# A change to a kernel

A Trainium2 kernel in Tile. Each change is traced through the code before it is run; then its result is given, and at the end why.

## The inputs

From the reference program:

~~~python
kernel_name = 'mk_xattn_ffn_d4_seqx_r4_a3c9ac'
~~~

The reference program's inputs, by name, type and shape:

~~~text
x: float32 [1, 2048, 256]
ctx_768: float32 [1, 1601, 192]
mask_BxS2_bf1: bool [1, 1601]
L0_xattn_Wq: float32 [256, 256]
L0_xattn_bq: float32 [256]
L0_xattn_Wkv: float32 [512, 192]
L0_xattn_bkv: float32 [512]
L0_xattn_Wo: float32 [256, 256]
L0_xattn_bo: float32 [256]
L0_ffn_gate_weight: float32 [16, 256]
L0_ffn_expert_up: float32 [16, 256, 128]
L0_ffn_expert_down: float32 [16, 128, 256]
L0_ffn_shared_up: float32 [256, 512]
L0_ffn_shared_down: float32 [512, 256]
L1_xattn_wq: float32 [256, 256]
L1_xattn_bq: float32 [256]
L1_xattn_wk: float32 [192, 256]
L1_xattn_bk: float32 [256]
L1_xattn_wv: float32 [192, 256]
L1_xattn_bv: float32 [256]
L1_xattn_wo: float32 [256, 256]
L1_xattn_bo: float32 [256]
L1_ffn_router_w: float32 [8, 256]
L1_ffn_w1: float32 [8, 1024, 256]
L1_ffn_b1: float32 [8, 1024]
L1_ffn_w2: float32 [8, 256, 1024]
L1_ffn_b2: float32 [8, 256]
L2_xattn_Wq: float32 [256, 256]
L2_xattn_bq: float32 [256]
L2_xattn_Wk: float32 [256, 192]
L2_xattn_bk: float32 [256]
L2_xattn_Wv: float32 [256, 192]
L2_xattn_bv: float32 [256]
L2_xattn_Wo: float32 [256, 256]
L2_xattn_bo: float32 [256]
L2_ffn_Wg: float32 [256, 8]
L2_ffn_bg: float32 [8]
L2_ffn_We: float32 [8, 256, 256]
L2_ffn_be: float32 [8, 256]
L3_xattn_Wq: float32 [256, 256]
L3_xattn_Wk: float32 [192, 256]
L3_xattn_Wv: float32 [192, 256]
L3_xattn_Wo: float32 [256, 256]
L3_ffn_router_w: float32 [256, 16]
L3_ffn_router_b: float32 [16]
L3_ffn_w_gate: float32 [16, 256, 352]
L3_ffn_w_up: float32 [16, 256, 352]
L3_ffn_w_down: float32 [16, 352, 256]
L3_ffn_sw_gate: float32 [256, 352]
L3_ffn_sw_up: float32 [256, 352]
L3_ffn_sw_down: float32 [352, 256]
~~~

## The kernel

This version passes the check below. Parts that the changes do not touch are left out, as marked.

~~~python
import math
from contextlib import ExitStack
import numpy as np
import concourse.bass as bass
import concourse.tile as tile
from concourse import mybir
from concourse.masks import make_identity
from concourse._compat import with_exitstack
F32 = mybir.dt.float32
I32 = mybir.dt.int32
U32 = mybir.dt.uint32
U8 = mybir.dt.uint8
AF = mybir.ActivationFunctionType
ALU = mybir.AluOpType
AX = mybir.AxisListType
P = 128
T = 2048
D = 256
DC = 192
M = 1601
NB = 4
BT = T // NB
NT = BT // P
NCH = (M + P - 1) // P
NG = 4
KB = [0, 512, 1024, 1536, 1601]
KEYB = [0, 401, 801, 1201, 1601]
NU = 13
LN_EPS = 1e-5
BIG = 2.0**100
CAP = 320
E3 = 16
F3 = 352
class Layer:
    def __init__(self, n, heads, biased, masked, fused_kv):
        self.n, self.H, self.biased, self.masked, self.fused = n, heads, biased, masked, fused_kv
        self.d = D // heads
        self.J = heads // NG
        self.S = P // self.J
        self.up = [g % 2 * self.d if self.J == 2 else 0 for g in range(NG)]
        self.steps = 1 if self.J == 4 else 2
        self.scale = 1.0 / math.sqrt(self.d)
LAYERS = [
# ... lines 44 to 49 left out
def block_stack(ctx: ExitStack, tc: tile.TileContext, I: dict, out: bass.AP):
    nc = tc.nc
    ctx.enter_context(nc.allow_non_contiguous_dma(reason="small padded loads"))
    const = ctx.enter_context(tc.tile_pool(name="const", bufs=1))
    big = ctx.enter_context(tc.tile_pool(name="big", bufs=1))
    wp = ctx.enter_context(tc.tile_pool(name="wp", bufs=1))
    act = ctx.enter_context(tc.tile_pool(name="act", bufs=2))
    small = ctx.enter_context(tc.tile_pool(name="small", bufs=2))
    ps = ctx.enter_context(tc.tile_pool(name="ps", bufs=1, space=bass.MemoryType.PSUM))
    dram = ctx.enter_context(tc.tile_pool(name="dram", bufs=1, space=bass.MemoryType.DRAM))
    def ps_one(name="ps_m"):
        return ps.tile([P, 512], F32, tag="m", bufs=7, name=name)
    def ps_acc():
        return ps.tile([P, 512], F32, tag="acc", bufs=1, name="ps_acc")
    ps_misc = ps_one
    x = []
    for b in range(NB):
        xb = big.tile([P, NT, D], F32, tag=f"x{b}", name=f"x{b}")
        nc.sync.dma_start(xb, I["x"][b * BT : (b + 1) * BT, :].rearrange("(t p) d -> p t d", p=P))
        x.append(xb)
    ctxT = big.tile([P, 2, M], F32, tag="ctxT", name="ctxT")
    nc.sync.dma_start(ctxT[:, 0, :], I["ctxT"][0:P, :])
# ... lines 72 to 74 left out
    ident = const.tile([P, P], F32, name="ident")
    make_identity(nc, ident)
    iota_i = const.tile([P, 16], I32, name="iota_i")
    nc.gpsimd.iota(iota_i, pattern=[[1, 16]], base=0, channel_multiplier=0)
    iota_e = const.tile([P, 16], F32, name="iota_e")
    nc.vector.tensor_copy(iota_e, iota_i)
    ones = const.tile([P, P], F32, name="ones")
    nc.vector.memset(ones, 1.0)
    upper = const.tile([P, P], F32, name="upper")
# ... lines 84 to 86 left out
    neg_half = const.tile([P, NT], F32, name="neg_half")
    nc.vector.memset(neg_half, -0.5)
    mcol8 = const.tile([P, NCH], U8, name="mcol8")
    nc.sync.dma_start(mcol8, I["mask_col"])
    mcol = const.tile([P, NCH], F32, name="mcol")
    nc.vector.tensor_scalar(mcol, mcol8, -1.0, BIG, ALU.add, ALU.mult)
    def load_attention(L):
        n, d, S, J, H = L.n, L.d, L.S, L.J, L.H
        W = {}
        wq_raw = wp.tile([P, 2, D], F32, tag="wq_raw", name=f"wq_raw{n}")
        nc.sync.dma_start(wq_raw, I[f"wq{n}"])
        wq = wp.tile([P, 2, H * S], F32, tag="wq", name=f"wq{n}")
# ... lines 99 to 101 left out
        for g in range(NG):
            hs, up = slice(g * J, (g + 1) * J), L.up[g]
            nc.gpsimd.tensor_copy(wqv[:, :, hs, up : up + d], wqr[:, :, hs])
        W["q"] = wq
        kw = 2 * D if L.fused else D
        wk_raw = wp.tile([P, 2, kw], F32, tag="wk_raw", name=f"wk_raw{n}")
        nc.sync.dma_start(wk_raw[:, 0, :], I[f"wk{n}"][0:P, :])
        nc.sync.dma_start(wk_raw[0 : DC - P, 1, :], I[f"wk{n}"][P:DC, :])
        if L.biased:
            nc.sync.dma_start(wk_raw[DC - P : C2, 1, :], I[f"bk{n}"])
        else:
            nc.vector.memset(wk_raw[DC - P : C2, 1, :], 0.0)
        if L.fused:
            kv = wk_raw.rearrange("p c (h two e) -> p c h two e", two=2, e=d)
            k_src, v_src = kv[:, :, :, 0, :], kv[:, :, :, 1, :]
        else:
            wv_raw = wp.tile([P, 2, D], F32, tag="wv_raw", name=f"wv_raw{n}")
            nc.sync.dma_start(wv_raw[:, 0, :], I[f"wv{n}"][0:P, :])
            nc.sync.dma_start(wv_raw[0 : DC - P, 1, :], I[f"wv{n}"][P:DC, :])
            if L.biased:
                nc.sync.dma_start(wv_raw[DC - P : C2, 1, :], I[f"bv{n}"])
            else:
                nc.vector.memset(wv_raw[DC - P : C2, 1, :], 0.0)
            k_src = wk_raw.rearrange("p c (h e) -> p c h e", e=d)
            v_src = wv_raw.rearrange("p c (h e) -> p c h e", e=d)
        W["v"] = v_src
        wk = wp.tile([P, 2, H * S], F32, tag="wk", name=f"wk{n}")
# ... lines 129 to 132 left out
        for g in range(NG):
            hs, up = slice(g * J, (g + 1) * J), L.up[g]
            nc.gpsimd.tensor_copy(wkv[:, 0, hs, up : up + d], k_src[:, 0, hs])
            nc.gpsimd.tensor_copy(wkv[0:C2, 1, hs, up : up + d], k_src[0:C2, 1, hs])
        W["k"] = wk
        if L.masked:
            mk = wp.tile([1, J, S], F32, tag="mk", name=f"mk{n}")
            nc.vector.memset(mk, 0.0)
            nc.vector.memset(mk[:, :, d + 1 : d + 2], 1.0)
            mrow8 = wp.tile([1, M], U8, tag="wB", bufs=2, name="mrow8")
            nc.sync.dma_start(mrow8, I["mask_row"])
            mrow = wp.tile([1, M], F32, tag="wA", bufs=2, name="mrow")
            nc.vector.tensor_scalar(mrow, mrow8, -1.0, BIG, ALU.add, ALU.mult)
            W["mk"], W["mrow"] = mk, mrow
        bq = wp.tile([P, NG], F32, tag="bq", name=f"bq{n}")
        nc.vector.memset(bq, 0.0)
        if L.biased:
            for j in range(J):
                if J == 4:
                    nc.sync.dma_start(bq[j * S : j * S + d, :], I[f"bq{n}"][j])
                else:
                    for g in range(NG):
                        at = j * S + L.up[g]
                        nc.sync.dma_start(bq[at : at + d, g : g + 1], I[f"bq{n}"][j, :, g : g + 1])
        if L.masked:
            row = small.tile([P, 1], F32, tag="row", name="row")
            nc.vector.tensor_reduce(
                row, ident.rearrange("p (j s) -> p s j", s=S)[:, d + 1, :], AX.X, ALU.add
            )
            nc.vector.tensor_copy(bq, row.to_broadcast([P, NG]))
        else:
            nc.vector.tensor_scalar(bq, bq, L.scale, None, ALU.mult)
        W["bq"] = bq
        wo = wp.tile([P, 2, D], F32, tag="wo", name=f"wo{n}")
        nc.sync.dma_start(wo, I[f"wo{n}"])
        W["o"] = wo
        if L.biased:
            bo1 = act.tile([1, D], F32, tag="mp", name=f"bo1_{n}")
            nc.sync.dma_start(bo1, I[f"bo{n}"])
            bo = wp.tile([P, D], F32, tag="bo", name=f"bo{n}")
# ... lines 173 to 175 left out
    def keys_values(L, W):
        n, d, S, J, H = L.n, L.d, L.S, L.J, L.H
        kT = big.tile([P, NG, M], F32, tag="kT", name=f"kT{n}")
        i = 0
        for g in range(NG):
            for lo, hi in zip(KEYB[:-1], KEYB[1:]):
                pk = ps_one()
                o = pk[:, 0 : hi - lo]
                nc.tensor.matmul(
                    o, W["k"][0:C1, 0, g * P : (g + 1) * P], ctxT[0:C1, 0, lo:hi], start=True, stop=False
                )
                nc.tensor.matmul(
                    o, W["k"][0:C2, 1, g * P : (g + 1) * P], ctxT[0:C2, 1, lo:hi],
                    start=False, stop=not L.masked,
                )
                if L.masked:
                    nc.tensor.matmul(
                        o, W["mk"].rearrange("o j s -> o (j s)"), W["mrow"][:, lo:hi], start=False, stop=True
                    )
                (nc.vector.tensor_copy if i % 2 else nc.scalar.copy)(kT[:, g, lo:hi], o)
                i += 1
        vw = H * (d + 1)
        V = big.tile([P, NCH, vw + S - d - 1], F32, tag="V", name=f"V{n}")
        nc.gpsimd.memset(V, 1.0)
        for c in range(NCH):
            cw = min(P, M - c * P)
            pv = ps_one()
            o = pv[0:cw, 0:D]
            nc.tensor.matmul(
                o, ctxT[0:C1, 0, c * P : c * P + cw], W["v"][0:C1, 0], start=True, stop=False
            )
            nc.tensor.matmul(
                o, ctxT[0:C2, 1, c * P : c * P + cw], W["v"][0:C2, 1], start=False, stop=True
            )
            (nc.vector.tensor_copy if c % 2 else nc.scalar.copy)(
                V[0:cw, c, 0:vw].rearrange("p (h e) -> p h e", e=d + 1)[:, :, 0:d],
                o.rearrange("p (h e) -> p h e", e=d),
            )
        return kT, V
    def project_queries(L, W, xnT, g):
        pq = ps_misc()
        for c in range(2):
            nc.tensor.matmul(
                pq, W["q"][:, c, g * P : (g + 1) * P], xnT[:, c, :], start=(c == 0), stop=(c == 1)
            )
        q1 = act.tile([P, BT], F32, tag="q", bufs=5, name="q1")
        nc.scalar.activation(q1, pq, AF.Identity, bias=W["bq"][:, g : g + 1], scale=L.scale)
        mx = small.tile([P, NT, L.J, len(KB) - 1], F32, tag="mx", name="mx")
        return q1, mx
    def max_unit(L, kT, q1, mx, g, j, u):
        at = j * L.S + L.up[g]
        rows = slice(at, at + 32)
        pm = ps_one()
        if u < NU - 1:
            t, kb = divmod(u, 3)
            nc.tensor.matmul(
                pm, q1[rows, t * P : (t + 1) * P], kT[rows, g, KB[kb] : KB[kb + 1]], start=True, stop=True
            )
            nc.vector.tensor_reduce(mx[:, t, j, kb : kb + 1], pm, AX.X, ALU.max)
            return
        w = KB[4] - KB[3]
        for t in range(NT):
            nc.tensor.matmul(
                pm[:, t * w : (t + 1) * w],
                q1[rows, t * P : (t + 1) * P],
                kT[rows, g, KB[3] : KB[4]],
                start=True,
                stop=True,
            )
        nc.vector.tensor_reduce(
            mx[:, :, j, 3:4], pm[:, 0 : NT * w].rearrange("p (t w) -> p t w", w=w), AX.X, ALU.max
        )
    def max_rows(L, mx, g):
        d, S = L.d, L.S
        mp = act.tile([P, NT, P], F32, tag="mp", name="mp")
        mpv = mp.rearrange("p t (j s) -> p t j s", s=S)
        nc.gpsimd.memset(mp, 0.0)
        if L.masked:
            nc.gpsimd.memset(mpv[:, :, :, d + 1 : d + 2], -1.0)
        at = d if L.up[g] == 0 else 0
        nc.vector.tensor_reduce(mpv[:, :, :, at : at + 1], mx, AX.X, ALU.max)
        return mp
    def with_maxima(q1, mp):
        pt = ps_misc()
        for t in range(NT):
            nc.tensor.transpose(pt[:, t * P : (t + 1) * P], mp[:, t, :], ident)
        nc.vector.tensor_tensor(q1, pt, q1, ALU.add)
        return q1
    def score(L, kT, q2, g, c, j, e):
        S = L.S
        cw = min(P, M - c * P)
        sp = ps_one("ps_s")[0:cw]
        nc.tensor.matmul(
            sp,
            kT[j * S : (j + 1) * S, g, c * P : c * P + cw],
            q2[j * S : (j + 1) * S, :],
            start=True,
            stop=True,
        )
        if L.masked:
            nc.scalar.activation(e[0:cw], sp, AF.Exp, bias=mcol[0:cw, c : c + 1])
        else:
            nc.scalar.activation(e[0:cw], sp, AF.Exp)
    def values(L, V, acc, es, g, c):
        d, S, J = L.d, L.S, L.J
        cw = min(P, M - c * P)
        for j in range(J):
            h = g * J + j
            nc.tensor.matmul(
                acc[j * S : (j + 1) * S, :],
                V[0:cw, c, h * (d + 1) : h * (d + 1) + S],
                es[j // 2][0:cw, j % 2, :],
                start=(c == 0),
                stop=(c == NCH - 1),
            )
    def normalise(L, a, g, o_tok):
        d, S, J = L.d, L.S, L.J
        pt = ps_misc()
        for t in range(NT):
            nc.tensor.transpose(pt[:, t * P : (t + 1) * P], a[:, t * P : (t + 1) * P], ident)
        ptv = pt.rearrange("p (t j s) -> p t j s", t=NT, s=S)
        rec = small.tile([P, NT, J, 1], F32, tag="rec", name="rec")
# ... lines 298 to 304 left out
    def outputs_T(o_tok):
        oT = act.tile([P, 2, BT], F32, tag="o_tok", bufs=2, name="oT")
        for c in range(2):
            pt = ps_misc()
            for t in range(NT):
                nc.tensor.transpose(pt[:, t * P : (t + 1) * P], o_tok[:, t, c * P : (c + 1) * P], ident)
            nc.scalar.copy(oT[:, c, :], pt)
        return oT
    def project(W, b, oT):
        for t in range(0, NT, 2):
            po = ps_misc()
            for tt in range(2):
                for c in range(2):
                    nc.tensor.matmul(
                        po[:, tt * D : (tt + 1) * D],
                        oT[:, c, (t + tt) * P : (t + tt + 1) * P],
                        W["o"][:, c, :],
                        start=(c == 0),
                        stop=(c == 1),
                    )
            xs = x[b][:, t : t + 2, :].rearrange("p t d -> p (t d)")
            nc.vector.tensor_tensor(xs, po, xs, ALU.add)
    def norm_rows(b):
        st = small.tile([P, NT, 6], F32, tag="st", name="st")
        mv = small.tile([P, NT, 2], F32, tag="mv", name="mv")
        for t in range(NT):
            nc.vector.bn_stats(st[:, t, :], x[b][:, t, :])
            nc.vector.bn_aggr(mv[:, t, :], st[:, t, :])
        ve = small.tile([P, NT], F32, tag="ve", name="ve")
        nc.vector.tensor_scalar(ve, mv[:, :, 1], LN_EPS, None, ALU.add)
        rs = small.tile([P, NT], F32, tag="rs", name="rs")
        nc.gpsimd.tensor_tensor(rs, ve, neg_half, ALU.pow)
        xn = act.tile([P, NT, D], F32, tag="xn", bufs=1, name="xn")
        for t in range(NT):
            nc.vector.tensor_scalar(
                xn[:, t, :], x[b][:, t, :], mv[:, t, 0:1], rs[:, t : t + 1], ALU.subtract, ALU.mult
            )
        return xn
    def norm_T(xn):
        xnT = act.tile([P, 2, BT], F32, tag="xnT", bufs=5, name="xnT")
        for c in range(2):
            pt = ps_misc()
            for t in range(NT):
                nc.tensor.transpose(pt[:, t * P : (t + 1) * P], xn[:, t, c * P : (c + 1) * P], ident)
            nc.scalar.copy(xnT[:, c, :], pt)
        return xnT
    ORDER = {
        4: "M0 S M2 S M3 S M1 P S S M2 S S M3 M0 P M1 S".split(),
        2: "M0 P P S S M2 M3 S M1 S".split(),
    }
    LEAD = {4: 8, 2: 15}
    def attention(L, W, kT, V, after):
        J = L.J
        steps = [(b, g) for b in range(NB) for g in range(NG)]
        nstep = len(steps)
        job = L.steps
        xn, xnT, q1s, q2s, accs, es, o_toks, tails = {}, {}, {}, {}, {}, {}, {}, {}
        stream = []
        m_first, m_last, p_last = {}, {}, {}
        ns, npv, nm = 0, 0, [0, 0, 0, 0]
        period = -LEAD[J]
        while npv < nstep * NCH:
            for k, tok in enumerate(ORDER[J]):
                slot = 2 * period + (2 * k >= len(ORDER[J]))
                if tok[0] == "M":
                    r = int(tok[1])
                    k, u = divmod(nm[r], NU)
                    if k * job < nstep:
                        i, j = (k, r) if J == 4 else (2 * k + r % 2, r // 2)
                        stream.append((slot, "M", i, j, u))
                        m_first.setdefault(i, slot)
                        m_last[i] = slot
                        nm[r] += 1
                elif period >= 0 and tok == "S" and ns < nstep * NCH * J:
                    n, j = divmod(ns, J)
                    stream.append((slot, "S", n // NCH, j, n % NCH))
                    ns += 1
                elif period >= 0 and tok == "P" and npv < nstep * NCH and (npv + 1) * J <= ns:
                    stream.append((slot, "P", npv // NCH, 0, npv % NCH))
                    p_last[npv // NCH] = slot
                    npv += 1
            period += 1
        begin, end = stream[0][0], stream[-1][0]
        agenda = {}
        def at(slot, f, *args):
            agenda.setdefault(max(slot, begin), []).append(lambda: f(*args))
        def rows(b):
            xn[b] = norm_rows(b)
            if L.biased:
                nc.gpsimd.tensor_tensor(
                    x[b], x[b], W["bo"].unsqueeze(1).to_broadcast([P, NT, D]), ALU.add
                )
        def rows_T(b):
            xnT[b] = norm_T(xn.pop(b))
        def begin_queries(i):
            b, g = steps[i]
            q1s[i] = project_queries(L, W, xnT[b], g)
        def end_queries(i):
            tails[i] = max_rows(L, q1s[i][1], steps[i][1])
        def end_queries_T(i):
            q2s[i] = with_maxima(q1s[i][0], tails.pop(i))
        def copy_out(i):
            a = act.tile([P, BT], F32, tag="a", bufs=1, name="a")
            nc.scalar.copy(a, accs.pop(i))
            tails[i] = a
        def divide(i):
            b, g = steps[i]
            if g == 0:
                o_toks[b] = act.tile([P, NT, D], F32, tag="o_tok", bufs=2, name="o_tok")
            normalise(L, tails.pop(i), g, o_toks[b])
        def turn(b):
            o_toks[b] = outputs_T(o_toks[b])
        def project_out(b):
            project(W, b, o_toks.pop(b))
        for i, (b, g) in enumerate(steps):
            if g == 0:
                at(m_first[i] - 7, rows, b)
                at(m_first[i] - 4, rows_T, b)
            at(m_first[i] - 1 - (i % job == 0), begin_queries, i)
            at(m_last[i] + 1, end_queries, i)
            at(m_last[i] + 2 + i % job, end_queries_T, i)
            at(p_last[i] + 2, divide, i)
            if g == NG - 1:
                at(p_last[i] + 3, turn, b)
                at(p_last[i] + 4, project_out, b)
                for k, f in enumerate(after(b)):
                    at(p_last[i] + 6 + 2 * k, f)
        pos = 0
        for slot in range(begin, max(end, *agenda) + 1):
            for f in agenda.pop(slot, ()):
                f()
            while pos < len(stream) and stream[pos][0] == slot:
                _, what, i, j, n = stream[pos]
                pos += 1
                g = steps[i][1]
                if what == "M":
                    max_unit(L, kT, *q1s[i], g, j, n)
                elif what == "S":
                    if j % 2 == 0:
                        es.setdefault((i, n), []).append(work("e"))
                    score(L, kT, q2s[i], g, n, j, es[i, n][j // 2][:, j % 2, :])
                else:
                    if n == 0:
                        accs[i] = ps_acc()
                    values(L, V, accs[i], es.pop((i, n)), g, n)
                    if n == NCH - 1:
                        copy_out(i)
    def bc(ap, n):
        return ap.unsqueeze(1).to_broadcast([P, n, ap.shape[-1]])
    def logits(xnT, wr, E):
        pl = ps_misc()
        o = pl[:, 0 : NT * E].rearrange("p (t e) -> p t e", e=E)
        for t in range(NT):
            for c in range(2):
                nc.tensor.matmul(
                    o[:, t, :], xnT[:, c, t * P : (t + 1) * P], wr[:, c, :], start=(c == 0), stop=(c == 1)
                )
        return o
    def top(vals):
        m8 = small.tile([P, NT, 8], F32, tag="m8", name="m8")
        i8 = small.tile([P, NT, 8], U32, tag="i8", name="i8")
        for t in range(NT):
            nc.vector.max(m8[:, t, :], vals[:, t, :])
            nc.vector.max_index(i8[:, t, :], m8[:, t, :], vals[:, t, :])
        i8f = small.tile([P, NT, 8], F32, tag="i8f", name="i8f")
        nc.vector.tensor_copy(i8f, i8)
        return m8, i8f
    def onehot(dst, i8f, k, E):
        nc.vector.tensor_tensor(
            dst, bc(iota_e[:, 0:E], NT), i8f[:, :, k : k + 1].to_broadcast([P, NT, E]), ALU.is_equal
        )
    def tmp(shape, tag):
        return small.tile([P, *shape], F32, tag=tag, name=tag)
    def softmax_rows(lg, E):
        mxr = tmp([NT, 1], "sm_m")
        nc.vector.tensor_reduce(mxr, lg, AX.X, ALU.max)
        e = tmp([NT, E], "r1")
        nc.vector.tensor_tensor(e, lg, mxr.to_broadcast([P, NT, E]), ALU.subtract)
        nc.scalar.activation(e, e, AF.Exp)
        s = tmp([NT, 1], "sm_s")
        nc.vector.tensor_reduce(s, e, AX.X, ALU.add)
        nc.vector.reciprocal(s, s)
        nc.vector.tensor_tensor(e, e, s.to_broadcast([P, NT, E]), ALU.mult)
        return e
    def two_hot(cw, i8f, w, E):
        o0, o1 = tmp([NT, E], "r2"), tmp([NT, E], "r3")
        for k, o in ((0, o0), (1, o1)):
            onehot(o, i8f, k, E)
            nc.vector.tensor_tensor(o, o, w[:, :, k : k + 1].to_broadcast([P, NT, E]), ALU.mult)
        nc.vector.tensor_tensor(cw, o0, o1, ALU.add)
    def weights_tile(b, E):
        return small.tile([P, NT, E], F32, tag=f"cw{b}", bufs=1, name=f"cw{b}")
    def route0(b, xnT, wr):
        E = 16
# ... lines 499 to 501 left out
        hi, lo = tmp([16, 2], "hi0"), tmp([16, 2], "lo0")
        nc.vector.tensor_tensor(hi, s4[:, :, 0:2], s4[:, :, 2:4], ALU.max)
        nc.vector.tensor_tensor(lo, s4[:, :, 0:2], s4[:, :, 2:4], ALU.min)
        a, c = tmp([16, 1], "a0"), tmp([16, 1], "c0")
        nc.vector.tensor_tensor(a, hi[:, :, 0:1], hi[:, :, 1:2], ALU.min)
        nc.vector.tensor_tensor(c, lo[:, :, 0:1], lo[:, :, 1:2], ALU.max)
        nc.vector.tensor_tensor(a, a, c, ALU.max)
        nc.vector.tensor_tensor(c, hi[:, :, 0:1], hi[:, :, 1:2], ALU.max)
        gs = tmp([NT, 8], "gs0")
        nc.vector.memset(gs, -1.0)
# ... lines 512 to 517 left out
        _, gi = top(gs)
# ... lines 519 to 529 left out
        _, ei = top(masked)
# ... lines 531 to 536 left out
        s = tmp([NT, 1], "s0")
        nc.vector.tensor_reduce(s, sel, AX.X, ALU.add)
        nc.vector.tensor_scalar(s, s, 1e-20, None, ALU.add)
        nc.vector.reciprocal(s, s)
# ... lines 541 to 545 left out
    def route1(b, xnT, wr):
        E = 8
# ... lines 548 to 573 left out
    def add_biases(b, cw, be, E):
        for t in range(NT):
            pt = ps_misc()
            nc.tensor.transpose(pt[0:E, 0:P], cw[:, t, :], ident)
            cT = tmp([P], "cT")
            nc.vector.tensor_copy(cT[0:E, :], pt[0:E, 0:P])
            po = ps_misc()
            nc.tensor.matmul(po[:, 0:D], cT[0:E, :], be, start=True, stop=True)
            nc.vector.tensor_tensor(x[b][:, t, :], po[:, 0:D], x[b][:, t, :], ALU.add)
    def row_bias(name, E):
        r1 = wp.tile([1, 16], F32, tag="rb1", name="rb1")
        nc.sync.dma_start(r1[:, 0:E], I[name])
        rb = wp.tile([P, 16], F32, tag="rb", name="rb")
        nc.gpsimd.partition_broadcast(rb[:, 0:E], r1[:, 0:E])
        return rb[:, 0:E]
    def router_weights(name, E):
        wr = wp.tile([P, 2, 16], F32, tag="wr", name="wr")
        nc.sync.dma_start(wr[:, :, 0:E], I[name])
        return wr[:, :, 0:E]
    def wa(shape, name):
        return wp.tile([P, *shape], F32, tag="wA", bufs=2, name=name)
    def wb(shape, name):
        return wp.tile([P, *shape], F32, tag="wB", bufs=2, name=name)
    def work(name):
        return act.tile([P, 2, BT], F32, tag="work", bufs=6, name=name)
    def ffn0(xnT):
        E = 16
# ... lines 601 to 603 left out
        def hidden(b, u0, u1):
            h = work("h")
            for i, u in enumerate((u0, u1)):
                pu = ps_one("ps_h")
                for c in range(2):
                    nc.tensor.matmul(pu, u(c), xnT[b][:, c, :], start=(c == 0), stop=(c == 1))
                nc.scalar.activation(h[:, i, :], pu, AF.Silu)
            return h
        for b in range(NB):
# ... lines 613 to 620 left out
            for t in range(0, NT, 2):
                pd = ps_one()
                for tt in range(2):
                    for f in range(4):
                        nc.tensor.matmul(
                            pd[:, tt * D : (tt + 1) * D],
                            hs[f // 2][:, f % 2, (t + tt) * P : (t + tt + 1) * P],
# ... lines 628 to 659 left out
    def ffn1(xnT):
        E, F = 8, 1024
        b1 = wp.tile([P, E, F // P], F32, tag="b1", name="b1")
        nc.sync.dma_start(b1, I["b1"])
        b2 = wp.tile([E, D], F32, tag="be", name="b2")
# ... lines 665 to 702 left out
    def ffn2(xnT):
        E = 8
        be = wp.tile([E, D], F32, tag="be", name="be")
# ... lines 706 to 732 left out
    FC = [(0, P), (P, 2 * P), (2 * P, F3)]
    SC = [(0, P), (P, 2 * P), (2 * P, CAP)]
    def ffn3(xnT, chosen, xn_dram):
        NTT = NB * NT
        TW = E3 * len(SC)
        table = dram.tile([P * TW, 1], I32, name="table")
        zero = const.tile([P, TW], I32, name="zero")
        nc.vector.memset(zero, 0)
        nc.sync.dma_start(table.rearrange("(p c) o -> p (c o)", p=P), zero)
        ids = const.tile([P, NTT], I32, name="ids")
        nc.gpsimd.iota(ids, pattern=[[P, NTT]], base=0, channel_multiplier=1)
        oh, idx, w = chosen
        both = act.tile([P, NTT, E3], F32, tag="mp", name="both")
# ... lines 746 to 750 left out
        base = act.tile([P, NTT, E3], F32, tag="mp", name="base")
# ... lines 752 to 756 left out
        before = act.tile([P, NTT, E3], F32, tag="mp", name="before")
# ... lines 758 to 760 left out
        def s16(name):
            return small.tile([P, NTT], F32, tag=name, bufs=1, name=name)
        prod = act.tile([P, NTT, E3], F32, tag="mp", name="prod")
        wk, rows = [], []
        for k in range(2):
# ... lines 766 to 768 left out
            within = s16(f"within{k}")
            nc.vector.tensor_scalar(within, pos, float(CAP), None, ALU.is_lt)
            wt = s16(f"wt{k}")
            nc.vector.tensor_tensor(wt, w[k], within, ALU.mult)
            wk.append(wt)
            c1, c2 = s16("c1"), s16("c2")
            nc.vector.tensor_scalar(c1, pos, float(P), None, ALU.is_ge)
            nc.vector.tensor_scalar(c2, pos, float(2 * P), None, ALU.is_ge)
            nc.vector.tensor_tensor(c1, c1, c2, ALU.add)
            at = s16(f"at{k}")
            nc.vector.tensor_scalar(at, c1, 1.0 - P * TW, None, ALU.mult)
            nc.vector.scalar_tensor_tensor(at, pos, float(TW), at, ALU.mult, ALU.add)
            nc.vector.scalar_tensor_tensor(at, idx[k], float(len(SC)), at, ALU.mult, ALU.add)
            past = s16("past")
            nc.vector.tensor_scalar(past, within, -1e6, 1e6, ALU.mult, ALU.add)
            nc.vector.tensor_tensor(at, at, within, ALU.mult)
            nc.vector.tensor_tensor(at, at, past, ALU.add)
            at_u = small.tile([P, NTT], U32, tag=f"at_u{k}", bufs=1, name=f"at_u{k}")
            nc.vector.tensor_copy(at_u, at)
            for t in range(NTT):
                nc.gpsimd.indirect_dma_start(
# ... lines 790 to 796 left out
            row = s16(f"row{k}")
            nc.vector.tensor_scalar(row, pos, float(CAP - 1), None, ALU.min)
            nc.vector.scalar_tensor_tensor(row, idx[k], float(CAP), row, ALU.mult, ALU.add)
            row_u = small.tile([P, NTT], U32, tag=f"row_u{k}", bufs=1, name=f"row_u{k}")
            nc.vector.tensor_copy(row_u, row)
            rows.append(row_u)
        slots = small.tile([P, E3, len(SC)], U32, tag="slots", bufs=1, name="slots")
        nc.sync.dma_start(
# ... lines 805 to 807 left out
        def load_mlp(src, e=None):
            def pick(name):
                return I[name] if e is None else I[name][:, e]
            gu, dn = wa([2, 2, F3], "gu"), wb([3, D], "dn3")
            nc.sync.dma_start(gu[:, 0], pick(f"{src}_gate"))
            nc.sync.dma_start(gu[:, 1], pick(f"{src}_up"))
            nc.sync.dma_start(dn[:, 0:2], pick(f"{src}_down"))
            nc.sync.dma_start(dn[0 : F3 - 2 * P, 2], pick(f"{src}_down_tail"))
            return gu, dn
        def mlp_hidden(gu, xT, n):
            hs = []
            h = None
            for f, (lo, hi) in enumerate(FC):
                fw = hi - lo
                pg = [ps_one("ps_h") for i in range(2)]
                for i in range(2):
                    for c in range(2):
                        nc.tensor.matmul(
                            pg[i][0:fw, 0:n], gu[:, i, c, lo:hi], xT[:, c, 0:n], start=(c == 0), stop=(c == 1)
                        )
                sg = act.tile([P, BT], F32, tag="q", bufs=5, name="sg")
                nc.scalar.activation(sg[0:fw, 0:n], pg[0][0:fw, 0:n], AF.Silu)
                if f % 2 == 0:
                    h = work("h3")
                nc.vector.tensor_tensor(h[0:fw, f % 2, 0:n], pg[1][0:fw, 0:n], sg[0:fw, 0:n], ALU.mult)
                hs.append(h[0:fw, f % 2, :])
            return hs
        gu, dn = load_mlp("sw")
        for b in range(NB):
            hs = mlp_hidden(gu, xnT[b], BT)
            for t in range(0, NT, 2):
                pd = ps_one()
                for tt in range(2):
                    for f, (lo, hi) in enumerate(FC):
                        nc.tensor.matmul(
                            pd[:, tt * D : (tt + 1) * D],
                            hs[f][:, (t + tt) * P : (t + tt + 1) * P],
                            dn[0 : hi - lo, f, :],
                            start=(f == 0),
                            stop=(f == len(FC) - 1),
                        )
                xs = x[b][:, t : t + 2, :].rearrange("p t d -> p (t d)")
                nc.vector.tensor_tensor(xs, pd, xs, ALU.add)
        ys_dram = dram.tile([E3 * CAP, D], F32, name="ys")
        for e in range(E3):
            gu, dn = load_mlp("w", e)
            xg = act.tile([P, len(SC), D], F32, tag="work", bufs=6, name="xg")
            for s, (lo, hi) in enumerate(SC):
                nc.gpsimd.indirect_dma_start(
                    out=xg[0 : hi - lo, s, :],
# ... lines 858 to 861 left out
            xT = act.tile([P, 2, CAP], F32, tag="work", bufs=6, name="xT")
            for c in range(2):
                pt = ps_misc()
                for s, (lo, hi) in enumerate(SC):
                    nc.tensor.transpose(
                        pt[:, lo:hi], xg[0 : hi - lo, s, c * P : (c + 1) * P], ident[0 : hi - lo, 0 : hi - lo]
                    )
                nc.scalar.copy(xT[:, c, :], pt[:, 0:CAP])
            hs = mlp_hidden(gu, xT, CAP)
            ys = act.tile([P, len(SC), D], F32, tag="o_tok", bufs=2, name="ys_sb")
            for s, (lo, hi) in enumerate(SC):
                pd = ps_one()
                for f, (flo, fhi) in enumerate(FC):
                    nc.tensor.matmul(
                        pd[0 : hi - lo, 0:D],
                        hs[f][:, lo:hi],
                        dn[0 : fhi - flo, f, :],
                        start=(f == 0),
                        stop=(f == len(FC) - 1),
                    )
                nc.vector.tensor_copy(ys[0 : hi - lo, s, :], pd[0 : hi - lo, 0:D])
                nc.sync.dma_start(ys_dram[e * CAP + lo : e * CAP + hi, :], ys[0 : hi - lo, s, :])
        for b in range(NB):
            for t in range(NT):
                y = act.tile([P, 2, D], F32, tag="q", bufs=5, name="y")
                for k in range(2):
                    tt = b * NT + t
                    nc.gpsimd.indirect_dma_start(
                        out=y[:, k, :],
                        out_offset=None,
                        in_=ys_dram,
                        in_offset=bass.IndirectOffsetOnAxis(ap=rows[k][:, tt : tt + 1], axis=0),
                    )
                    nc.vector.scalar_tensor_tensor(
# ... lines 896 to 900 left out
    W = load_attention(LAYERS[0])
    kT, V = keys_values(LAYERS[0], W)
    xn_dram = dram.tile([T, D], F32, name="xn_dram")
    for L in LAYERS:
        n = L.n
        if n == 0:
            wr = router_weights("gate0", 16)
        elif n == 1:
            wr = router_weights("router1", 8)
        elif n == 2:
            wr, br = router_weights("wg2", 8), row_bias("bg2", 8)
        else:
            wr, br = router_weights("router3", E3), row_bias("router_b3", E3)
            o3 = [
                small.tile([P, NB * NT, E3], F32, tag=f"o3{k}", bufs=1, name=f"o3{k}") for k in range(2)
            ]
            i3 = [small.tile([P, NB * NT], F32, tag=f"i3{k}", bufs=1, name=f"i3{k}") for k in range(2)]
            w3 = [small.tile([P, NB * NT], F32, tag=f"w3{k}", bufs=1, name=f"w3{k}") for k in range(2)]
        xnT, cws = {}, {}
        kept = {}
        def route(b):
            if n == 0:
                cws[b] = route0(b, xnT[b], wr)
            elif n == 1:
                cws[b] = route1(b, xnT[b], wr)
            elif n == 2:
                w, i8f = top2_softmax(xnT[b], wr, br, 8, 0.0)
                cws[b] = weights_tile(b, 8)
                two_hot(cws[b], i8f, w, 8)
            else:
                w, i8f = top2_softmax(xnT[b], wr, br, E3, 1e-9)
                at = slice(b * NT, (b + 1) * NT)
                for k in range(2):
                    onehot(o3[k][:, at, :], i8f, k, E3)
                    nc.vector.tensor_copy(i3[k][:, at], i8f[:, :, k])
                    nc.vector.tensor_copy(w3[k][:, at], w[:, :, k])
        def after(b):
            def rows():
                kept[b] = norm_rows(b)
                if n == 3:
                    nc.sync.dma_start(
                        xn_dram[b * BT : (b + 1) * BT, :].rearrange("(t p) d -> p t d", p=P), kept[b]
                    )
                    nc.gpsimd.tensor_tensor(x[b], x[b], kept[b], ALU.add)
            def rows_T():
                xnT[b] = norm_T(kept.pop(b))
            return rows, rows_T, lambda: route(b)
        with tc.manual_schedule(engines={mybir.EngineType.PE}):
            attention(L, W, kT, V, after)
        if n < 3:
            W = load_attention(LAYERS[n + 1])
            kT, V = keys_values(LAYERS[n + 1], W)
        if n == 0:
            ffn0(xnT)
        elif n == 1:
            ffn1(xnT)
        elif n == 2:
            ffn2(xnT)
        else:
            ffn3(xnT, (o3, i3, w3), xn_dram)
def _layout(a):
    g = {}
    def put(name, v):
        g[name] = np.ascontiguousarray(v)
    def rows(w):
        return w.reshape(2, P, -1).transpose(1, 0, 2)
    put("x", a["x"][0])
    put("ctxT", a["ctx_768"][0].T)
    mask = a["mask_BxS2_bf1"]
    put("mask_row", mask)
    put("mask_col", np.pad(mask[0], (0, NCH * P - M)).reshape(NCH, P).T)
    def attention(L, wq, wk, wv, wo, bq=None, bk=None, bv=None, bo=None):
        n = L.n
        put(f"wq{n}", rows(wq))
        put(f"wk{n}", wk)
        if wv is not None:
            put(f"wv{n}", wv)
        put(f"wo{n}", rows(wo))
        if bq is not None:
            put(f"bq{n}", bq.reshape(NG, L.J, L.d).transpose(1, 2, 0))
            put(f"bk{n}", bk[None])
            if bv is not None:
                put(f"bv{n}", bv[None])
            put(f"bo{n}", bo[None])
    p = "L0_xattn_"
    attention(LAYERS[0], a[p + "Wq"].T, a[p + "Wkv"].T, None, a[p + "Wo"].T, a[p + "bq"], a[p + "bkv"], None, a[p + "bo"])
    p = "L1_xattn_"
    attention(LAYERS[1], a[p + "wq"], a[p + "wk"], a[p + "wv"], a[p + "wo"], a[p + "bq"], a[p + "bk"], a[p + "bv"], a[p + "bo"])
    p = "L2_xattn_"
    attention(LAYERS[2], a[p + "Wq"].T, a[p + "Wk"].T, a[p + "Wv"].T, a[p + "Wo"].T, a[p + "bq"], a[p + "bk"], a[p + "bv"], a[p + "bo"])
    p = "L3_xattn_"
    attention(LAYERS[3], a[p + "Wq"], a[p + "Wk"], a[p + "Wv"], a[p + "Wo"])
    p = "L0_ffn_"
    put("gate0", rows(a[p + "gate_weight"].T))
    put("expert_up", a[p + "expert_up"].reshape(16, 2, P, P).transpose(2, 0, 1, 3))
    put("expert_down", a[p + "expert_down"].transpose(1, 0, 2))
    put("shared_up", rows(a[p + "shared_up"]))
    put("shared_down", a[p + "shared_down"].reshape(4, P, D).transpose(1, 0, 2))
    p = "L1_ffn_"
    put("router1", rows(a[p + "router_w"].T))
    put("w1", a[p + "w1"].transpose(0, 2, 1).reshape(8, 2, P, 1024).transpose(2, 0, 1, 3))
    put("b1", a[p + "b1"].reshape(8, 8, P).transpose(2, 0, 1))
    put("w2", a[p + "w2"].transpose(0, 2, 1).reshape(8, 8, P, D).transpose(2, 0, 1, 3))
    put("b2", a[p + "b2"])
    p = "L2_ffn_"
    put("wg2", rows(a[p + "Wg"]))
    put("bg2", a[p + "bg"][None])
    put("we", rows(a[p + "We"].transpose(2, 0, 1).reshape(D, 8 * D)))
    put("be", a[p + "be"])
    p = "L3_ffn_"
    put("router3", rows(a[p + "router_w"]))
    put("router_b3", a[p + "router_b"][None])
    for s, t in (("gate", "w_gate"), ("up", "w_up")):
        put(f"w_{s}", a[p + t].reshape(E3, 2, P, F3).transpose(2, 0, 1, 3))
        put(f"sw_{s}", rows(a[p + "s" + t]))
    put("w_down", a[p + "w_down"][:, : 2 * P].reshape(E3, 2, P, D).transpose(2, 0, 1, 3))
    put("w_down_tail", a[p + "w_down"][:, 2 * P :].transpose(1, 0, 2))
    put("sw_down", rows(a[p + "sw_down"][: 2 * P]))
    put("sw_down_tail", a[p + "sw_down"][2 * P :])
    return g
def kernel(**inputs):
# ... lines 1022 to 1025 left out
    aps = {
        k: nc.dram_tensor(f"in_{k}", v.shape, mybir.dt.from_np(v.dtype), kind="ExternalInput").ap()
        for k, v in arrays.items()
    }
    out = nc.dram_tensor("out_x", (T, D), F32, kind="ExternalOutput").ap()
    with tile.TileContext(nc) as tc:
        block_stack(tc, aps, out)
    r = run_bass_kernel_spmd(nc, [{f"in_{k}": v for k, v in arrays.items()}], core_ids=[0])
    return r.results[0]["out_x"].reshape(1, T, D)
~~~

## The check

Each version is built for the chip and then run in the instruction-level simulator with its race detector on. The run must end, and the outputs must be finite and agree with the reference within bounds. A version can fail by a data race, a semaphore race, a deadlock, NaN or inf, wrong values, a read of memory that it has not written, or a refusal by the build. The simulator fills memory that was never written with NaN and refuses most reads of bytes that still belong to an earlier tile. Tile gives a tile its slot at its first write; tiles of one tag take their slots in the order in which the code first writes them, while other ready work may be reordered; a deadlock over slots is found when the kernel is built.

## Change 1, to the kernel above

~~~diff
--- before.py
+++ after.py
@@ -224,27 +224,33 @@
         return q1, mx
     def max_unit(L, kT, q1, mx, g, j, u):
         at = j * L.S + L.up[g]
-        rows = slice(at, at + 32)
+        t, kb = divmod(u, 3)
         pm = ps_one()
-        if u < NU - 1:
-            t, kb = divmod(u, 3)
-            nc.tensor.matmul(
-                pm, q1[rows, t * P : (t + 1) * P], kT[rows, g, KB[kb] : KB[kb + 1]], start=True, stop=True
+        nc.tensor.matmul(
+            pm,
+            q1[at : at + 32, t * P : (t + 1) * P],
+            kT[at : at + 32, g, KB[kb] : KB[kb + 1]],
+            start=True,
+            stop=True,
+        )
+        nc.vector.tensor_reduce(mx[:, t, j, kb : kb + 1], pm, AX.X, ALU.max)
+    def max_tails(L, kT, heads):
+        w = KB[4] - KB[3]
+        pms = [ps_one() for _ in heads]
+        for t in range(NT):
+            for pm, (q1, mx, g, j) in zip(pms, heads):
+                at = j * L.S + L.up[g]
+                nc.tensor.matmul(
+                    pm[:, t * w : (t + 1) * w],
+                    q1[at : at + 32, t * P : (t + 1) * P],
+                    kT[at : at + 32, g, KB[3] : KB[4]],
+                    start=True,
+                    stop=True,
+                )
+        for pm, (q1, mx, g, j) in zip(pms, heads):
+            nc.vector.tensor_reduce(
+                mx[:, :, j, 3:4], pm[:, 0 : NT * w].rearrange("p (t w) -> p t w", w=w), AX.X, ALU.max
             )
-            nc.vector.tensor_reduce(mx[:, t, j, kb : kb + 1], pm, AX.X, ALU.max)
-            return
-        w = KB[4] - KB[3]
-        for t in range(NT):
-            nc.tensor.matmul(
-                pm[:, t * w : (t + 1) * w],
-                q1[rows, t * P : (t + 1) * P],
-                kT[rows, g, KB[3] : KB[4]],
-                start=True,
-                stop=True,
-            )
-        nc.vector.tensor_reduce(
-            mx[:, :, j, 3:4], pm[:, 0 : NT * w].rearrange("p (t w) -> p t w", w=w), AX.X, ALU.max
-        )
     def max_rows(L, mx, g):
         d, S = L.d, L.S
         mp = act.tile([P, NT, P], F32, tag="mp", name="mp")
@@ -350,7 +356,7 @@
         return xnT
     ORDER = {
         4: "M0 S M2 S M3 S M1 P S S M2 S S M3 M0 P M1 S".split(),
-        2: "M0 P P S S M2 M3 S M1 S".split(),
+        2: "P P S S S S M0 M1 M2 M3".split(),
     }
     LEAD = {4: 8, 2: 15}
     def attention(L, W, kT, V, after):
@@ -360,7 +366,7 @@
         job = L.steps
         xn, xnT, q1s, q2s, accs, es, o_toks, tails = {}, {}, {}, {}, {}, {}, {}, {}
         stream = []
-        m_first, m_last, p_last = {}, {}, {}
+        m_last, p_last = {}, {}
         ns, npv, nm = 0, 0, [0, 0, 0, 0]
         period = -LEAD[J]
         while npv < nstep * NCH:
@@ -370,11 +376,14 @@
                     r = int(tok[1])
                     k, u = divmod(nm[r], NU)
                     if k * job < nstep:
+                        nm[r] += 1
                         i, j = (k, r) if J == 4 else (2 * k + r % 2, r // 2)
-                        stream.append((slot, "M", i, j, u))
-                        m_first.setdefault(i, slot)
-                        m_last[i] = slot
-                        nm[r] += 1
+                        if u < NU - 1:
+                            stream.append((slot, "M", i, j, u))
+                        elif all(m == nm[r] for m in nm):
+                            stream.append((slot, "T", k * job, 0, 0))
+                            for i in range(k * job, (k + 1) * job):
+                                m_last[i] = slot
                 elif period >= 0 and tok == "S" and ns < nstep * NCH * J:
                     n, j = divmod(ns, J)
                     stream.append((slot, "S", n // NCH, j, n % NCH))
@@ -416,39 +425,61 @@
             o_toks[b] = outputs_T(o_toks[b])
         def project_out(b):
             project(W, b, o_toks.pop(b))
+        points = sorted({m_last[i] + 2 for i in range(nstep)})
+        point = {i: points.index(m_last[i] + 2) for i in range(nstep)}
+        def next_point(slot):
+            return min([p for p in points if p >= slot], default=slot)
         for i, (b, g) in enumerate(steps):
+            k = point[i] - 2 * (J == 4) - 1 * (J == 2)
+            q_slot = points[k] if k >= 0 else begin
             if g == 0:
-                at(m_first[i] - 7, rows, b)
-                at(m_first[i] - 4, rows_T, b)
-            at(m_first[i] - 1 - (i % job == 0), begin_queries, i)
+                k -= 1
+                r_slot = points[k] if k >= 0 else begin
+                at(r_slot - 4, rows, b)
+                at(r_slot, rows_T, b)
+            at(q_slot, begin_queries, i)
             at(m_last[i] + 1, end_queries, i)
-            at(m_last[i] + 2 + i % job, end_queries_T, i)
-            at(p_last[i] + 2, divide, i)
+            at(points[point[i]], end_queries_T, i)
+        for i, (b, g) in enumerate(steps):
+            slot = next_point(p_last[i] + 2) if J == 4 else p_last[i] + 2
+            at(slot, divide, i)
             if g == NG - 1:
-                at(p_last[i] + 3, turn, b)
-                at(p_last[i] + 4, project_out, b)
-                for k, f in enumerate(after(b)):
-                    at(p_last[i] + 6 + 2 * k, f)
+                slot = next_point(slot + 1)
+                at(slot, turn, b)
+                slot = next_point(slot + 1)
+                at(slot, project_out, b)
+                a_rows, a_rows_T, a_route = after(b)
+                at(slot + 1, a_rows)
+                slot = next_point(slot + 3)
+                at(slot, a_rows_T)
+                at(next_point(slot + 1), a_route)
         pos = 0
-        for slot in range(begin, max(end, *agenda) + 1):
-            for f in agenda.pop(slot, ()):
+        with tc.manual_schedule(engines={mybir.EngineType.PE}):
+            for slot in range(begin, end + 1):
+                for f in agenda.pop(slot, ()):
+                    f()
+                while pos < len(stream) and stream[pos][0] == slot:
+                    _, what, i, j, n = stream[pos]
+                    pos += 1
+                    g = steps[i][1]
+                    if what == "M":
+                        max_unit(L, kT, *q1s[i], g, j, n)
+                    elif what == "T":
+                        heads = [(*q1s[k], steps[k][1], j) for j in range(J) for k in range(i, i + job)]
+                        max_tails(L, kT, heads)
+                    elif what == "S":
+                        if j % 2 == 0:
+                            es.setdefault((i, n), []).append(work("e"))
+                        score(L, kT, q2s[i], g, n, j, es[i, n][j // 2][:, j % 2, :])
+                    else:
+                        if n == 0:
+                            accs[i] = ps_acc()
+                        values(L, V, accs[i], es.pop((i, n)), g, n)
+                        if n == NCH - 1:
+                            copy_out(i)
+        for slot in sorted(agenda):
+            for f in agenda[slot]:
                 f()
-            while pos < len(stream) and stream[pos][0] == slot:
-                _, what, i, j, n = stream[pos]
-                pos += 1
-                g = steps[i][1]
-                if what == "M":
-                    max_unit(L, kT, *q1s[i], g, j, n)
-                elif what == "S":
-                    if j % 2 == 0:
-                        es.setdefault((i, n), []).append(work("e"))
-                    score(L, kT, q2s[i], g, n, j, es[i, n][j // 2][:, j % 2, :])
-                else:
-                    if n == 0:
-                        accs[i] = ps_acc()
-                    values(L, V, accs[i], es.pop((i, n)), g, n)
-                    if n == NCH - 1:
-                        copy_out(i)
     def bc(ap, n):
         return ap.unsqueeze(1).to_broadcast([P, n, ap.shape[-1]])
     def logits(xnT, wr, E):
@@ -945,8 +976,7 @@
             def rows_T():
                 xnT[b] = norm_T(kept.pop(b))
             return rows, rows_T, lambda: route(b)
-        with tc.manual_schedule(engines={mybir.EngineType.PE}):
-            attention(L, W, kT, V, after)
+        attention(L, W, kT, V, after)
         if n < 3:
             W = load_attention(LAYERS[n + 1])
             kT, V = keys_values(LAYERS[n + 1], W)
~~~

### Trace

1. Hunks in order.
 - `max_unit` keeps only u in 0..11; the new `max_tails` writes four PSUM tiles of tag `m` (bufs=7) and mx column 3.
 - `ORDER[2]` is reordered.
 - `m_first` goes; at unit 12 a single "T" entry replaces four "M" entries.
 - Agenda slots are rounded to `points`. This moves tags `xn` (bufs=1), `xnT` (5), `q` (5), `mx` (2), `mp` (2), `a` (1) and `o_tok` (2).
 - `manual_schedule` moves inside `attention`; the agenda left after `end` runs outside it.

2. Stream for J=4. `ORDER[4]` has 18 tokens. Each half holds one of each M, four S and one P, so each slot carries one unit per row, one chunk of scores and at most one P. LEAD 8 gives begin = -16. Step i has its units in slots 13i-16..13i-4. In both halves M1 is the last M token, so `all(m == nm[r] for m in nm)` holds only there when u = 12: M0 sees counts 13,12,12,12 and fails, M1 sees 13 four times. One T is emitted at 13i-4, and `m_last[i]` = 13i-4. No head loses its tail.

3. Stream for J=2. Period p has P P S S S in slot 2p and S M0 M1 M2 M3 in slot 2p+1. LEAD 15 puts the first M at -29 = begin. Job k (steps 2k, 2k+1) ends with T at M3 in slot 26k-5, where all counts match. `points` are 26k-3, eight of them, and `point[i]` = i//2. The first score of step 2k is chunk 26k, at slot 26k; `end_queries_T` at 26k-3 precedes it. In period 1 `(npv + 1) * J <= ns` reads 2<=4 and 4<=4, so the P tokens lag by one period, behind their scores.

4. `max_tails` operands. For J=4 (S=32), at = 0,32,64,96 in one group. For J=2 the comprehension gives (j0,2k),(j0,2k+1),(j1,2k),(j1,2k+1), with `up` 0 or 32, hence rows 0,32,64,96 again. Could two row tiles meet in one bank? The Trainium skill's PSUM page warns that different row tiles must not write one bank at the same time. Here `pms = [ps_one() for _ in heads]` gives each head its own bank, and the four t writes into a bank share one row tile. `start=True` clears written-bits and not data, so the earlier 65 columns survive. Columns 0..259 are written and exactly those are reduced. Four live tiles fit in seven, and their reduces need nothing from later PE work.

5. Every mx element written? Units 0..11 give t 0..3 and kb 0..2; tails fill kb 3 for all t. `max_rows` at `m_last[i] + 1` comes after T. The mx slots for J=2: two are live per job, and `end_queries` at 26k-4 frees them before the next job's first unit at 26k-3. `mp` holds two tiles at 26k-4 and both are popped at 26k-3, which is exactly bufs=2.

6. Tag `q`, five slots.
 - J=4: step i is projected at `points[i-2]` = 13i-28. Step i-4 finished scoring at 13i-40; step i-3 finishes at 13i-27. Live: i-3..i, four.
 - J=2: job k is projected at 26k-29. For k=2 this is slot 23: step 0 ended in period 6, step 1 scores until slot 25, steps 2 and 3 are waiting, and 4 and 5 are new. That makes exactly five. The q slot of step 0 is freed by earlier PE work, so the fixed PE order closes this.
 - At slot -3 `end_queries_T` of 0 and 1 is appended before `begin_queries` of 2 and 3, since the loop runs in i order.

7. `xnT` and `xn`. J=4: `rows_T(b)` is at `points[4b-3]`, its last user `begin_queries(4b+3)` at `points[4b+1]`. `rows_T(b+1)` shares that slot but is appended later. J=2: `rows_T(b)` at `points[2b-2]`, first query at `points[2b-1]`, last at `points[2b]`. At most four `xnT` are live, the after-tiles included. Could the single `xn` be taken by `a_rows` between `rows` and `rows_T`, with PE waiting in the wrong order?
 - J=4: attention windows are `points[4m]`+9 to `points[4m+1]`; after windows are `points[4m+3]`+1 to `points[4m+4]`. Disjoint.
 - J=2: attention windows are 45..49 and 97..101; after windows are 102..127, 154..179, 181..183, 213..215. Disjoint.

8. `a` and `acc`. J=4: copy_out(i) at 13i+13, divide at `points[i+2]` = 13i+24, next copy at 13i+26. For i=14 no point is left, so divide falls at 197 and the next copy at 208. J=2: copy at 13i+14 or 13i+13, divide two slots later, the next copy at least ten after that. Each `a` is consumed before the next. `tails` is keyed by i, and its mp entry is popped long before copy_out puts `a` there.

9. `o_tok`, two slots, shared by `o_tok` and `oT`. J=4: turn(b) and divide(4b+4) both fall on `points[4b+6]`, and the second loop appends turn first. Then oT and the new o_tok fill the two slots. project_out frees oT one point later.

10. `o_tok` for J=2. divide(4) is at 13*4+16 = 68, while turn(0) is next_point(55) = 75. So o_tok[0] and o_tok[1] hold both slots when `oT` wants one. Does this lock? The first write of oT is `nc.scalar.copy(oT[:, c, :], pt)` for c=0. It waits for o_tok[0], whose last readers are the c=1 transposes. These write a second `m` tile and wait neither for oT nor for the scalar copy. They follow directly in PE order, then o_tok[0] is released and oT takes its slot. Only the scalar copy waits, so there is no cycle.

11. The next trips repeat it. project_out(0) at 101 frees oT; divide(8) at 120 takes that slot; turn(1) at 127 again waits only for its own transposes; project_out(1) is at 153. Then divide(12) at 172, turn(2) at 179, project_out(2) at 180. For b=3, turn falls at 211, in the leftover loop. At no time are three tiles needed without one being finished by PE work already in order. The PSUM pts of the turn take two of seven slots.

12. Leftover agenda. `end` = 208 for both J. divide(15) at 210 and the rest run in `for slot in sorted(agenda)`, in ascending order and after `copy_out(15)`. All four after-routes run before the ffn reads `xnT`. Outside the manual block PE work may be reordered, but the tracked dependencies still hold.

13. Work tiles: J=2 adds two e tiles per period after two P tokens, at most four of six. J=4 is unchanged. Names: `m_first` has no reader left; `after(b)` returns three callables, matching the unpacking. The omitted parts of `normalise` and the routers are untouched by the diff, though their left-out lines cannot be checked.

14. Weighing. Indices, banks and first writes agree with the old computation. The riskiest new accesses are the exactly full `q` tag at slot 23 and the early second `o_tok` for J=2; the first closes by step 0 having ended in period 6, the second by the c=1 transposes not depending on `nc.scalar.copy(oT[:, c, :], pt)`. A slot deadlock is the remaining doubt; the forecast is a pass.

Verdict before the run: it passes the check (chance of passing: 82 in 100).

### Result

The version passed the check. It also gave the right result on a Trainium2 chip.

## Why change 1 passed

A near version deadlocked:

~~~text
DeadlockException: Deadlock detected!
Tile rb_23933 (needed by I-23934, InstPartitionBroadcast from kernel.py::618) is waiting for a slot of tag 'rb' (without tag= or offset=, a tile's tag is its name) of pool 'wp' (bufs=1); all of that tag's slots are held by rb_19133.
Tile wq3_23316 (needed by I-23317, InstMemset from kernel.py::99) is waiting for a slot of tag 'wq' of pool 'wp' (bufs=1); all of that tag's slots are held by wq2_16387.
Tile bq3_23349 (needed by I-23350, InstMemset from kernel.py::148) is waiting for a slot of tag 'bq' of pool 'wp' (bufs=1); all of that tag's slots are held by bq2_16413.
[cut]
~~~

From that version to this one:

~~~diff
--- before.py
+++ after.py
@@ -442,5 +442,5 @@
             at(points[point[i]], end_queries_T, i)
         for i, (b, g) in enumerate(steps):
-            slot = next_point(p_last[i] + 2)
+            slot = next_point(p_last[i] + 2) if J == 4 else p_last[i] + 2
             at(slot, divide, i)
             if g == NG - 1:
~~~

The tightest place is tag `a`, which has bufs=1, together with `ps_acc`, also bufs=1, under a fixed TensorE order.

For J=2 the P tokens run one period late, so `copy_out` of steps 0, 1, 2 and 3 falls at slots 14, 26, 40 and 52. With `p_last[i] + 2`, `divide` falls at 16, 28, 42 and 54. Each `a` is therefore read before the next copy, at least ten slots ahead.

The near version rounded up with `next_point(p_last[i] + 2)`. The J=2 points are 26k-3, so `divide(1)` moves from 28 to 49. At slot 40 `copy_out(2)` needs the slot of `a` that step 1 still holds. Step 3's first `values` matmul, also at slot 40, needs the acc bank that this copy must empty. The transposes that would free `a` stand later in the same TensorE order: a cycle.

For J=4 the points are 13 apart, so the rounding gives at most 13i+24 (197 for i=14, where no point is left), still before the next copy at 13i+26.

The message prints only `rb`, `wq` and `bq`, whose slots are held by earlier tiles such as wq2_16387. These are likely downstream waits behind a stalled attention. `a` is not named and the message is cut. The slot rule comes from the check's text, the cycle from the code.

The trace in hindsight. The forecast was right. Step 8 decided it: `divide` two slots after each J=2 copy and the next copy "at least ten after that", which recounts correctly. It did not follow the chain through the acc bank, and step 14 named tags `q` and `o_tok` as the riskiest instead.

Step 7 is false at the end of J=4: "`points[4m+3]`+1 to `points[4m+4]`" fails for m=3, since points stops at index 15. That window is 194..196, and b=3 uses 213..215. They remain disjoint from the attention windows. Its J=2 list also leaves out the attention windows of b=0, at begin (-29), and of b=1, at -7..-3; both lie before the first after window at 102, so its "Disjoint" still holds.

Step 2's "M0 sees counts 13,12,12,12" holds for even steps; odd steps give 13,12,13,13. The T still falls on M1.

The pass settles step 14's slot-deadlock doubt. Step 13 marks the left-out lines of `normalise` and the routers.

To carry over. When consumers of a bufs=1 tile are rounded to coarser points inside a fixed TensorE order, compare each rounded slot with the slot of the next write of that tag, separately for each layer shape.
